# A change to a kernel

A Trainium2 kernel in raw Bass. Each change is traced through the code before it is run; then its result is given, and at the end why.

## The inputs

The reference program's inputs, by name, type and shape:

~~~text
x: float32 [16, 100, 512]
ctx_2048: float32 [16, 361, 512]
mask_BxS2_ik0: int32 [16, 361]
L0_xattn_ln1_w: float32 [512]
L0_xattn_ln1_b: float32 [512]
L0_xattn_ln2_w: float32 [512]
L0_xattn_ln2_b: float32 [512]
L0_xattn_maa_x: float32 [512]
L0_xattn_maa_w: float32 [512]
L0_xattn_maa_k: float32 [512]
L0_xattn_maa_v: float32 [512]
L0_xattn_maa_r: float32 [512]
L0_xattn_maa_g: float32 [512]
L0_xattn_maa_w1: float32 [512, 160]
L0_xattn_maa_w2: float32 [5, 32, 512]
L0_xattn_time_decay: float32 [512]
L0_xattn_decay_w1: float32 [512, 64]
L0_xattn_decay_w2: float32 [64, 512]
L0_xattn_faaaa: float32 [32, 16, 1]
L0_xattn_Wr: float32 [512, 512]
L0_xattn_Wk: float32 [512, 512]
L0_xattn_Wv: float32 [512, 512]
L0_xattn_Wg: float32 [512, 512]
L0_xattn_Wo: float32 [512, 512]
L0_xattn_gn_w: float32 [512]
L0_xattn_gn_b: float32 [512]
L0_xattn_fmaa_k: float32 [512]
L0_xattn_fmaa_r: float32 [512]
L0_xattn_fWk: float32 [512, 512]
L0_xattn_fWr: float32 [512, 512]
L0_xattn_fWv: float32 [512, 512]
L1_xattn_q_w: float32 [512, 512]
L1_xattn_q_b: float32 [512]
L1_xattn_kv_w: float32 [512, 1024]
L1_xattn_kv_b: float32 [1024]
L1_xattn_out_w: float32 [512, 512]
L1_xattn_out_b: float32 [512]
L1_xattn_postnorm_w: float32 [512]
L1_xattn_mlp_w1: float32 [512, 2048]
L1_xattn_mlp_b1: float32 [2048]
L1_xattn_mlp_w2: float32 [2048, 512]
L1_xattn_mlp_b2: float32 [512]
~~~

## The kernel

This version passes the check below. Parts that the changes do not touch are left out, as marked.

~~~python
from contextlib import ExitStack
import numpy as np
import concourse.bass as bass
from concourse import mybir
F32 = mybir.dt.float32
F32R = mybir.dt.float32r
I32 = mybir.dt.int32
ALU = mybir.AluOpType
ACT = mybir.ActivationFunctionType
P = 128
SEQS, LEN, C = 16, 100, 512
CTX = 361
CT = C // P
GROUPS = 4
GB = SEQS // GROUPS
GT = GB * LEN
TOK = SEQS * LEN
RH, RS = 32, 16
HPT = P // RS
MIX, MIXR = 5, 32
DECR = 64
AH, AD = 16, 32
KEYS = CTX + LEN
KT_N = 4
KT_W = 116
# ... lines 26 to 33 left out
MIX_ORDER = [1, 2, 3, 4, 0]
# ... lines 35 to 42 left out
VECS = ["ln1_w", "ln1_b", "ln2_w", "ln2_b", "maa_x", "maa_w", "maa_k", "maa_v", "maa_r", "maa_g",
        "time_decay", "faaaa", "gn_w", "gn_b", "fmaa_k", "fmaa_r", "q_b", "k_b", "v_b", "out_b",
        "postnorm_w", "mlp_b2"]
NVEC = len(VECS) * CT + FT
def spread(ap, axis, n):
    a = ap.unsqueeze(axis)
    return a.broadcast_to(list(a.shape[:axis]) + [n] + list(a.shape[axis + 1:]))
class Signal:
    def __init__(self, nc, ctx, name, per=1):
        self.sem, self.per = ctx.enter_context(nc.semaphore(name)), per
    def at(self, turn, k=None):
        k = self.per if k is None else k
        return turn * self.per + k
class Memory:
    def __init__(self, nc):
        self.nc, self.word = nc, 0
    def at(self, word):
        self.word = word
    def lay(self, name, shape, dt=F32):
# ... lines 62 to 65 left out
        return t[tuple(slice(None) for _ in shape)]
# ... lines 67 to 72 left out
class Results:
    def __init__(self, nc, ctx, name, banks, readers):
        self.banks, self.readers = banks, list(readers.values())
        self.order = {key: i for i, key in enumerate(readers)}
        n = len(banks)
        self.full = [Signal(nc, ctx, f"{name}{b}_full", len(self.readers[b::n])) for b in range(n)]
    def bank(self, key):
        return self.banks[self.order[key] % len(self.banks)]
    def claim(self, eng, turn, key):
        i, n = self.order[key], len(self.banks)
        if i >= n:
            signal, k = self.readers[i - n]
            eng.wait_ge(signal.sem, signal.at(turn, k))
        else:
            signal, _ = self.readers[i::n][-1]
            eng.wait_ge(signal.sem, signal.at(turn, 0))
        return self.banks[i % n]
    def filled(self, ins, key):
        ins.then_inc(self.full[self.order[key] % len(self.banks)].sem, 1)
# ... lines 92 to 96 left out
def rwkv_perceiver(nc, xT, ctxT, mask, edgeT, s0T, vecs, w_mix1, w_mix2, w_dec1, w_dec2, w_kvrg,
                   w_off, w_q, w_kv, w_out, w_mlp1, w_mlp2, heads, heads_sum, heads_back, out):
    with ExitStack() as ctx:
# ... lines 100 to 113 left out
        rstd = sb("rstd", [P, GT])
# ... lines 115 to 119 left out
        mix1 = sb("mix1", [P, CT, MIX * MIXR])
# ... lines 121 to 127 left out
        ext = sb("ext", [P, CT, GB, LEN + 1])
        edge_sb = sb("edge_sb", [P, CT, GB])
        mixed_s = [mem.split(f"mixed{j}", [P, CT, GT]) for j in range(1, MIX)]
        mixed_w = tile_ct("mixed_w")
        rec_out = sb("rec_out", [P, MIX, CT, GT])
        k_sb, v_sb, r_sb, w_sb, g_sb = (rec_out[:, n] for n in range(MIX))
# ... lines 134 to 144 left out
        x_in3 = tile_ct("x_in3")
        ext3 = sb("ext3", [P, CT, GB, LEN + 1])
        edge3 = sb("edge3", [P, CT, GB])
        shift3 = tile_ct("shift3")
        half_2_at = mem.word
        xr_s, xk_s, kk_s = (mem.split(n, [P, CT, GT]) for n in ("xr", "xk", "kk"))
# ... lines 151 to 175 left out
        q_raw = [tile_ct(f"q_raw{p}", LEN) for p in range(2)]
        q_hi, q_lo = ([tile_ct(f"{n}{p}", LEN, F32R) for p in range(2)] for n in ("q_hi", "q_lo"))
        mask_f = [sb(f"mask_f{p}", [P, KPAD]) for p in range(2)]
        probs = [sb(f"probs{t}", [P, KPAD]) for t in range(4)]
        pT_hi, pT_lo = ([sb(f"{n}{t}", [P, KT_N, LEN], F32R) for t in range(4)] for n in ("pT_hi", "pT_lo"))
        o_tok = sb("o_tok", [P, C])
        o_T = tile_ct("o_T", LEN)
# ... lines 183 to 200 left out
        def vcol(name, ct):
            i = VECS.index(name) * CT + ct
            return vec[:, i:i + 1]
        def bias1(m):
            return vec[:, len(VECS) * CT + m:len(VECS) * CT + m + 1]
        def by_seq(ap):
            return ap.rearrange("p (b l) -> p b l", b=GB)
        def group_cols(dram, g):
            return dram[:, :, bass.ds(g * GT, GT)].rearrange("c p n -> p c n")
        def sig(name, per=1):
            return Signal(nc, ctx, name, per)
# ... lines 212 to 230 left out
        mixx_ready = sig("mixx_ready", CT)
        mix_rank, mix_t_hi, mix_t_lo = (sig(n, 2) for n in ("mix_rank", "mix_t_hi", "mix_t_lo"))
        mix2_hi, mix2_lo = sig("mix2_hi", 2), sig("mix2_lo", 2)
        mix_scaled = sig("mix_scaled", MIX * CT)
        mixed_ready = sig("mixed_ready", MIX)
        mixed_hi = sig("mixed_hi", MIX - 1)
        mixed_lo = sig("mixed_lo", MIX - 1)
        dec_rank = sig("dec_rank")
        dec_exp = sig("dec_exp", CT)
# ... lines 240 to 247 stand in the diff
        pick_set = sig("pick_set")
        tile_in = [sig(f"tile_in{ct}") for ct in range(CT)]
        v_hi_set, v_lo_set = sig("v_hi_set", CT), sig("v_lo_set", CT)
        vals_full = sig("vals_full", UNITS)
        start_state = sig("start_state", UNITS)
        outer_ready = sig("outer_ready", UNITS)
        scanned = sig("scanned", UNITS)
        weighed = sig("weighed", UNITS)
        summed = sig("summed", UNITS)
# ... lines 257 to 264 left out
        y_centred = sig("y_centred", CT)
        y_square = sig("y_square", CT)
        y_std = sig("y_std")
        y_rstd = sig("y_rstd")
        y_scaled = sig("y_scaled", CT)
        y_gated = sig("y_gated", CT)
        y_hi_set, y_lo_set = sig("y_hi_set", CT), sig("y_lo_set", CT)
        x2_ready = sig("x2_ready", CT)
        centred3 = sig("centred3")
# ... lines 274 to 284 stand in the diff
        kk_hi_set, kk_lo_set = sig("kk_hi_set", CT), sig("kk_lo_set", CT)
        ff_ready = sig("ff_ready", CT)
        x3_ready = sig("x3_ready", CT)
        x3_hi_set, x3_lo_set = sig("x3_hi_set"), sig("x3_lo_set")
        q_ready = sig("q_ready", CT)
        x3_stored, q_stored = sig("x3_stored"), sig("q_stored")
        readers = {("ymean", ct): (y_centred, ct + 1) for ct in range(CT)} | {"yvar": (y_std, 1)}
        readers |= {("yback", ct): (y_scaled, ct + 1) for ct in range(CT)}
        readers |= {("o", ct): (x2_ready, ct + 1) for ct in range(CT)}
        readers |= {"mean2": (centred3, 1), "var2": (std3, 1)}
        r1 = Results(nc, ctx, "r1_", bank[0:3], readers)
        readers = {(n, ct): (done, ct + 1) for n, done in (("fr", rr_ready), ("fk", relu_ready), ("fv", ff_ready), ("q", q_ready))
                   for ct in range(CT)}
        r2 = Results(nc, ctx, "r2_", bank[3:7], readers)
# ... lines 299 to 348 left out
        loads = [
            (vec, vecs), (mix1, rows(w_mix1)), (mix2a_s[2], w_mix2[0:P, :]), (mix2b_s[2], w_mix2[P:MIX * MIXR, :]),
# ... lines 351 to 355 left out
        def _(sp):
# ... lines 357 to 360 left out
            def store_rec(g):
                for n, ready in enumerate((k_ready, v_ready, r_ready, w_ready, g_ready)):
                    sp.wait_ge(ready.sem, ready.at(g))
# ... lines 364 to 376 left out
            sp.wait_ge(v_ready.sem, v_ready.at(GROUPS - 1))
# ... lines 378 to 381 left out
            for n, src in enumerate([w_off[m] for m in range(4)] + [w_q]):
# ... lines 383 to 398 left out
            def load_x3(g):
                sp.wait_ge(ext3_ready.sem, ext3_ready.at(g, 0))
                sp.dma_start(x_in3, group_cols(xT, g)).then_inc(x3_in.sem, 16)
# ... lines 402 to 407 left out
            def load_h(b):
                sp.dma_start(h_raw[:, :, 0:CTX], ctxT[bass.ds(b, 1)].rearrange("o c p n -> (o p) c n")).then_inc(h_in.sem, 16)
                sp.dma_start(h_raw[:, :, CTX:KEYS], x_mid[:, :, bass.ds(b * LEN, LEN)].rearrange("c p n -> p c n")).then_inc(h_in.sem, 16)
# ... lines 411 to 416 left out
            sp.wait_ge(xk_ready.sem, xk_ready.at(GROUPS - 1))
# ... lines 418 to 424 left out
            def load_q(b, p):
                sp.dma_start(q_raw[p], q_mid[:, :, bass.ds(b * LEN, LEN)].rearrange("c p n -> p c n")).then_inc(q_in[p].sem, 16)
                sp.dma_start(mask_i[p][0:LEN, :], mask[bass.ds(b, 1), :].broadcast_to([LEN, CTX])).then_inc(q_in[p].sem, 16)
# ... lines 428 to 432 left out
            def store_o(b, turn, k):
                sp.wait_ge(oT_ready.sem, oT_ready.at(turn, k))
                sp.dma_start(o_mid[:, :, bass.ds(b * LEN, LEN)].rearrange("c p n -> p c n"), o_T).then_inc(o_stored.sem, 16)
# ... lines 436 to 471 left out
        def _(pe):
            mm = nc.tensor.matmul
            pe.wait_ge(consts_set.sem, consts_set.per)
            def exact(ps, weights, moving, first, last):
                mm(ps, weights[0], moving[0], start=first, stop=False)
                mm(ps, weights[1], moving[0], start=False, stop=False)
                return mm(ps, weights[0], moving[1], start=False, stop=last)
            def project(res, g, key, w, ct, src):
                ps = res.claim(pe, g, key)
                cols = slice(ct * P, (ct + 1) * P)
                for kt in range(CT):
                    last = exact(ps[:, 0:GT], (w[0][:, kt, cols], w[1][:, kt, cols]), (src[0][:, kt, :], src[1][:, kt, :]), kt == 0, kt == CT - 1)
                res.filled(last, key)
# ... lines 485 to 492 left out
                    last = mm(bank[6][:, 0:GT], mean_ones, scratch[:, kt, :], start=kt == 0, stop=kt == CT - 1)
                last.then_inc(var_full.sem, 1)
            def projections(g, first, last_group):
                pe.wait_ge(mixx_ready.sem, mixx_ready.at(g))
                for key, lo, hi in (("rank4", 0, P), ("rank1", P, MIX * MIXR)):
                    ps = ra.claim(pe, g, key)
                    for kt in range(CT):
                        last = mm(ps[0:hi - lo, 0:GT], mix1[:, kt, lo:hi], scratch[:, kt, :], start=kt == 0, stop=kt == CT - 1)
                    ra.filled(last, key)
# ... lines 502 to 515 stand in the diff
                    pe.wait_ge(mixed_lo.sem, mixed_lo.at(g, n + 1))
                    if n == 2:
                        pe.wait_ge(mixed_ready.sem, mixed_ready.at(g))
                        ps = ra.claim(pe, g, "dec1")
                        for kt in range(CT):
                            last = mm(ps[0:DECR, 0:GT], dec1[:, kt, :], mixed_w[:, kt, :], start=kt == 0, stop=kt == CT - 1)
                        ra.filled(last, "dec1")
                        if not last_group:
                            var_1(g + 1)
                    if n == 3:
                        pe.wait_ge(dec_rank.sem, dec_rank.at(g))
                        for ct in range(CT):
                            ps = ra.claim(pe, g, ("dec2", ct))
# ... lines 529 to 534 stand in the diff
            var_1(0)
            pe.wait_ge(loaded.sem, ALL_LOADED)
            projections(0, True, False)
            with pe.Fori(1, GROUPS - 1) as g:
                projections(g, False, False)
            projections(GROUPS - 1, False, True)
            pe.wait_ge(w_ready.sem, w_ready.at(GROUPS - 1))
            pe.wait_ge(g_ready.sem, g_ready.at(GROUPS - 1))
            pe.wait_ge(pick_set.sem, 1)
            def recurrence(g, u, first):
                if u < UNITS:
# ... lines 546 to 550 left out
                    for i in range(4):
                        rows_i = slice(32 * i, 32 * i + 32)
# ... lines 553 to 578 left out
            def y_mean(g):
                pe.wait_ge(yg_in.sem, 32 * g + 32)
                for ct in range(CT):
                    ps = r1.claim(pe, g, ("ymean", ct))
                    r1.filled(mm(ps[:, 0:GT], block_ones, y_s[2][:, ct, :], start=True, stop=True), ("ymean", ct))
            def y_var(g):
                ps = r1.claim(pe, g, "yvar")
# ... lines 586 to 588 left out
                r1.filled(last, "yvar")
            def y_back(g):
                pe.wait_ge(y_rstd.sem, y_rstd.at(g))
                for ct in range(CT):
                    ps = r1.claim(pe, g, ("yback", ct))
                    r1.filled(mm(ps[:, 0:GT], heads_back_sb[:, ct, :], rstd[0:RH, :], start=True, stop=True), ("yback", ct))
# ... lines 595 to 600 left out
            def mean_2(g):
                pe.wait_ge(x2_ready.sem, x2_ready.at(g))
                ps = r1.claim(pe, g, "mean2")
                for kt in range(CT):
                    last = mm(ps[:, 0:GT], mean_ones, x2[:, kt, :], start=kt == 0, stop=kt == CT - 1)
                r1.filled(last, "mean2")
            def var_2(g):
                pe.wait_ge(square3.sem, square3.at(g))
                ps = r1.claim(pe, g, "var2")
                for kt in range(CT):
                    last = mm(ps[:, 0:GT], mean_ones, squares[:, kt, :], start=kt == 0, stop=kt == CT - 1)
                r1.filled(last, "var2")
            def channel_mixing(g, n):
# ... lines 614 to 626 stand in the diff
                    y_back(n)
                if g is not None:
                    pe.wait_ge(kk_lo_set.sem, kk_lo_set.at(g))
                    for ct in range(CT):
                        project(r2, g, ("fv", ct), w_off_s[3], ct, kk_s)
                if n is not None:
                    y_project(n)
                    mean_2(n)
                if g is not None:
# ... lines 636 to 651 left out
            def make_kv(i, p, n, kts):
# ... lines 653 to 657 left out
                for kt in kts:
                    h = (h_hi[p][:, kt, :], h_lo[p][:, kt, :])
                    if n < CT:
                        cols = slice(n * P, (n + 1) * P)
                        last = exact(ps[:, 0:KPAD], (w_k[0][:, kt, cols], w_k[1][:, kt, cols]), h, kt == 0, kt == CT - 1)
                    else:
                        cols = slice((n - CT) * KT_W, (n - CT + 1) * KT_W)
                        last = exact(ps[0:KT_W, :], (h[0][:, cols], h[1][:, cols]), (w_v[0][:, kt, :], w_v[1][:, kt, :]), kt == 0, kt == CT - 1)
# ... lines 666 to 669 left out
            def attend(i, t, first, last):
                p, h = divmod(t, AH)
                if t < PAIR:
# ... lines 673 to 675 left out
                    ct, rows_h = h // 4, slice(AD * (h % 4), AD * (h % 4) + AD)
                    if t >= 2 or not first:
                        pe.wait_ge(s_masked.sem, s_masked.at(i, t - 1))
                    exact(bank[t % 2][0:LEN, 0:KPAD], (q_hi[p][rows_h, ct, :], q_lo[p][rows_h, ct, :]),
# ... lines 680 to 683 left out
                if runs(x, first):
# ... lines 685 to 687 left out
                    for k in range(KT_N):
                        done = nc.tensor.transpose(bank[2 + x % 2][0:KT_W, k * LEN:(k + 1) * LEN], probs[x % 4][0:LEN, k * KT_W:(k + 1) * KT_W], ident[0:LEN, 0:LEN])
                    done.then_inc(t_full.sem, 1)
                x = t - PV_LAG
                if runs(x, first):
# ... lines 693 to 700 left out
                    ps = bank[5 - h_x // (AH // 2)][0:LEN, h_x % (AH // 2) * 2 * AD:(h_x % (AH // 2) + 1) * 2 * AD]
                    for k in range(KT_N):
                        mm(ps, pT_hi[x % 4][0:KT_W, k, :], v_all[b % 2][0:KT_W, k, h_x].rearrange("p s d -> p (s d)"), start=k == 0, stop=False)
                        done = mm(ps[:, 0:AD], pT_lo[x % 4][0:KT_W, k, :], v_all[b % 2][0:KT_W, k, h_x, 0, :], start=False, stop=k == KT_N - 1)
                    done.then_inc(pv_done.sem, 1)
                if h == 5 and runs((p - 1) * AH, first):
                    pe.wait_ge(o_ready.sem, o_ready.at(i, p))
                    for ct in range(CT):
                        done = nc.tensor.transpose(bank[4][:, ct * LEN:(ct + 1) * LEN], o_tok[0:LEN, ct * P:(ct + 1) * P], ident[0:LEN, 0:LEN])
                    done.then_inc(oT_full.sem, 1)
# ... lines 711 to 719 left out
            def project_out(g):
                pe.wait_ge(attn_in.sem, 32 * g + 32)
                for ct in range(CT):
                    ps = rf.claim(pe, g, ("o", ct))
                    for kt in range(CT):
                        last = mm(ps[:, 0:GT], w_o[:, kt, ct * P:(ct + 1) * P], attn[:, kt, :], start=kt == 0, stop=kt == CT - 1)
                    rf.filled(last, ("o", ct))
            def mean_square(g):
                pe.wait_ge(sq_ready.sem, sq_ready.at(g))
                ps = rf.claim(pe, g, "ms")
                for kt in range(CT):
                    last = mm(ps[:, 0:GT], mean_ones, square_c[:, kt, :], start=kt == 0, stop=kt == CT - 1)
                rf.filled(last, "ms")
            def mlp(g, first, last_group):
                pe.wait_ge(mid_lo_set.sem, mid_lo_set.at(g))
                for f in range(FT + 2):
                    if f < FT:
                        c, cols = f // CT, slice(f % CT * P, (f % CT + 1) * P)
# ... lines 738 to 740 left out
                        for kt in range(CT):
                            last = exact(bank[4 + f % 2][:, 0:GT], (w_1[c][0][:, kt, cols], w_1[c][1][:, kt, cols]),
                                         (mid_hi[:, kt, :], mid_lo[:, kt, :]), kt == 0, kt == CT - 1)
                        last.then_inc(hid_full.sem, 1)
                    if f >= 2:
# ... lines 746 to 749 left out
                        for ct in range(CT):
                            if e == 0:
                                pe.wait_ge(out_ready.sem, out_ready.at(g, 0))
                            cols = slice(ct * P, (ct + 1) * P)
                            last = exact(bank[ct][:, 0:GT], (w_2[e // CT][0][:, e % CT, cols], w_2[e // CT][1][:, e % CT, cols]),
                                         (hid_hi[e % 4], hid_lo[e % 4]), e == 0, e == FT - 1)
                        last.then_inc(hid_used.sem, 1)
                    if not last_group and f == 3:
                        project_out(g + 1)
                    if not last_group and f == 7:
# ... lines 760 to 767 left out
        def _(act):
# ... lines 769 to 778 left out
            def affine_1(g):
                act.wait_ge(mixed_ready.sem, mixed_ready.at(g, 0))
                af(ext[:, :, :, 0], edge_sb, ACT.Copy).then_inc(ext_ready.sem, 1)
                act.wait_ge(normed.sem, normed.at(g))
                for ct in range(CT):
                    af(ext[:, ct, :, 1:LEN + 1], by_seq(xa[:, ct, :]), ACT.Identity,
                       bias=vcol("ln1_b", ct), scale=vcol("ln1_w", ct)).then_inc(ext_ready.sem, 1)
            def evict(g, name, dst, fn, ready):
                for ct in range(CT):
                    ps = ra.take(act, g, (name, ct))
                    af(dst[:, ct, :], ps[:, 0:GT], fn).then_inc(ready.sem, 1)
            def projections(g, first, last_group):
                ps = ra.take(act, g, "rank4")
                af(mix_t4_s[2], ps[:, 0:GT], ACT.Tanh).then_inc(mix_rank.sem, 1)
                ps = ra.take(act, g, "rank1")
                af(mix_t1_s[2], ps[0:MIXR, 0:GT], ACT.Tanh).then_inc(mix_rank.sem, 1)
# ... lines 795 to 808 stand in the diff
                ps = ra.take(act, g, "dec1")
                af(dec_t, ps[0:DECR, 0:GT], ACT.Tanh).then_inc(dec_rank.sem, 1)
                if not last_group:
                    std_1(g + 1)
                evict(g, "r", r_sb, ACT.Copy, r_ready)
                if not last_group:
                    affine_1(g + 1)
                for ct in range(CT):
                    ps = ra.take(act, g, ("dec2", ct))
                    af(mixed_w[:, ct, :], ps[:, 0:GT], ACT.Exp, bias=vcol("time_decay", ct)).then_inc(dec_exp.sem, 1)
                for ct in range(CT):
                    act.wait_ge(dec_exp.sem, dec_exp.at(g, ct + 1))
                    af(by_seq(w_sb[:, ct, :])[:, :, 1:LEN], by_seq(mixed_w[:, ct, :])[:, :, 0:LEN - 1],
# ... lines 822 to 827 left out
            for w in (mix2a_s, mix2b_s):
                af(w[0], w[2], ACT.Copy).then_inc(mix2_hi.sem, 1)
# ... lines 830 to 834 left out
            af(pick_r, pick, ACT.Copy).then_inc(pick_set.sem, 1)
            def high_v(g, ct, used):
                act.wait_ge(tile_in[ct].sem, 32 * g + 32)
                act.wait_ge(vals_full.sem, used)
                af(v_hi2[ct % 2], rec_in[ct][:, 1, :], ACT.Copy).then_inc(v_hi_set.sem, 1)
            def recurrence(g, u, first, last):
# ... lines 841 to 844 left out
                af(ring[u % RING].rearrange("p j (b l) -> p j b l", b=GB)[:, :, :, 0], s0_in[ct][:, q], ACT.Copy).then_inc(start_state.sem, 1)
# ... lines 846 to 855 left out
            for n in range(5):
                await_weights(act, "off", n)
                af(w_off_s[n][0], w_off_s[n][2], ACT.Copy).then_inc(off_hi.sem, 1)
# ... lines 859 to 862 left out
            def channel_mixing(g, n):
# ... lines 864 to 874 left out
                if g is not None:
                    for ct in range(CT + 1):
# ... lines 877 to 879 left out
                        if ct > 0:
                            act.wait_ge(kk_ready.sem, kk_ready.at(g, ct))
                            af(kk_s[0][:, ct - 1, :], kk_s[2][:, ct - 1, :], ACT.Copy).then_inc(kk_hi_set.sem, 1)
                if n is None:
                    for m, w in enumerate((w_k, w_v)):
                        await_weights(act, "kv", m)
                        af(w[0], w[2], ACT.Copy).then_inc(kv_w_hi.sem, 1)
                if n is not None:
                    for ct in range(CT):
                        act.wait_ge(y_gated.sem, y_gated.at(n, ct + 1))
                        af(y_s[0][:, ct, :], y_s[2][:, ct, :], ACT.Copy).then_inc(y_hi_set.sem, 1)
                if g is not None:
                    act.wait_ge(x3_ready.sem, x3_ready.at(g))
                    af(kk_s[0], x3_raw, ACT.Copy).then_inc(x3_hi_set.sem, 1)
                if n is not None:
                    act.wait_ge(centred3.sem, centred3.at(n))
                    af(squares, x_in3, ACT.Square).then_inc(square3.sem, 1)
                if g is not None:
                    act.wait_ge(q_stored.sem, 16 * g)
                    for ct in (0, 1):
                        ps = r2.take(act, g, ("q", ct))
                        af(q_out[:, ct, :], ps[:, 0:GT], ACT.Identity, bias=vcol("q_b", ct)).then_inc(q_ready.sem, 1)
                if n is not None:
                    ps = r1.take(act, n, "var2")
                    af(std, ps[:, 0:GT], ACT.Sqrt, bias=eps[:, 0:1]).then_inc(std3.sem, 1)
                if g is not None:
                    for ct in (2, 3):
                        ps = r2.take(act, g, ("q", ct))
                        af(q_out[:, ct, :], ps[:, 0:GT], ACT.Identity, bias=vcol("q_b", ct)).then_inc(q_ready.sem, 1)
# ... lines 909 to 921 stand in the diff
            channel_mixing(GROUPS - 1, None)
            def split_h(i, p, used):
                act.wait_ge(h_in.sem, 64 * i + 32 * p + 32)
                act.wait_ge(kv_full.sem, used)
                af(h_hi[p], h_raw, ACT.Copy).then_inc(h_hi_set.sem, 1)
            def split_q(i, p, used):
                act.wait_ge(q_in[p].sem, 32 * i + 32)
                act.wait_ge(s_full.sem, used)
                af(q_hi[p], q_raw[p], ACT.Copy).then_inc(q_hi_set.sem, 1)
            def high_kv(i, p, n):
                act.wait_ge(kv_full.sem, kv_full.at(i, p * 8 + n + 1))
                ps = bank[6 + n % 2]
                if n < CT:
                    af(kT_hi[p][:, n, :], ps[:, 0:KPAD], ACT.Identity, bias=vcol("k_b", n)).then_inc(kv_hi_set.sem, 1)
                else:
                    af(v_all[p][0:KT_W, n - CT, :, 0, :], ps[0:KT_W, :].rearrange("p (h d) -> p h d", h=AH), ACT.Copy).then_inc(kv_hi_set.sem, 1)
            def attend(i, t, first, last):
                p, h = divmod(t, AH)
                x = t - HI_LAG
                if runs(x, first):
# ... lines 942 to 944 left out
                    af(pT_hi[x % 4][0:KT_W, :, :], bank[2 + x % 2][0:KT_W, 0:KT_N * LEN].rearrange("p (k n) -> p k n", k=KT_N), ACT.Copy).then_inc(pT_hi_set.sem, 1)
                x = t - 1
                if runs(x, first):
                    b, h_x = divmod(x, AH)
                    act.wait_ge(s_masked.sem, s_masked.at(i, x + 1))
                    af(probs[x % 4][0:LEN, 0:KEYS], probs[x % 4][0:LEN, 0:KEYS], ACT.Exp, bias=row_max[0:LEN, h_x:h_x + 1], scale=-1.0,
                       accum_out=row_sum[b % 2][0:LEN, h_x:h_x + 1]).then_inc(p_ready.sem, 1)
# ... lines 952 to 959 left out
                if h == 6 and runs((p - 1) * AH, first):
# ... lines 961 to 963 left out
                    for ct in range(CT):
                        done = af(o_T[:, ct, :], bank[4][:, ct * LEN:(ct + 1) * LEN], ACT.Identity, bias=vcol("v_b", ct))
                    done.then_inc(oT_ready.sem, 1)
# ... lines 967 to 986 left out
            def high_w(n):
# ... lines 988 to 990 left out
                af(w[0], w[2], ACT.Copy).then_inc(mlp_w_hi.sem, 1)
            def high_mid(g):
                act.wait_ge(mid_ready.sem, mid_ready.at(g))
                act.wait_ge(hid_full.sem, hid_full.at(g, 0))
                af(mid_hi, mid, ACT.Copy).then_inc(mid_hi_set.sem, 1)
            def mlp(g, first, last_group):
                for f in range(FT):
# ... lines 998 to 1003 left out
                    if not last_group and f == 4:
                        norm_c(g + 1)
                    if not last_group and f == 8:
                        root_c(g + 1)
                if not last_group:
# ... lines 1009 to 1017 left out
        def _(pool):
            tt = nc.gpsimd.tensor_tensor
            with pool.Fori(0, GROUPS) as g:
                for n in range(MIX):
                    pool.wait_ge(mix_scaled.sem, mix_scaled.at(g, (n + 1) * CT))
                    m = (mixed_s[n][2] if n < MIX - 1 else mixed_w).rearrange("p c (b l) -> p c b l", b=GB)
                    tt(m, m, ext[:, :, :, 1:LEN + 1], ALU.add).then_inc(mixed_ready.sem, 1)
            def low_v(g, ct):
                pool.wait_ge(v_hi_set.sem, v_hi_set.at(g, ct + 1))
                tt(v_lo2[ct % 2], rec_in[ct][:, 1, :], v_hi2[ct % 2].bitcast(F32), ALU.subtract).then_inc(v_lo_set.sem, 1)
            def recurrence(g, last):
                for u in range(UNITS):
# ... lines 1030 to 1035 left out
                    tt(ring[u % RING], ring[u % RING], spread(rec_in[ct][:, 2, :], 1, 4), ALU.mult).then_inc(weighed.sem, 1)
# ... lines 1037 to 1040 left out
            with pool.Fori(0, GROUPS) as g:
                for ct in range(CT):
                    pool.wait_ge(relu_ready.sem, relu_ready.at(g, ct + 1))
                    tt(kk_s[2][:, ct, :], kk_s[2][:, ct, :], kk_s[2][:, ct, :], ALU.mult).then_inc(kk_ready.sem, 1)
            def split_h(i, p):
                pool.wait_ge(h_hi_set.sem, h_hi_set.at(i, p + 1))
                tt(h_lo[p], h_raw, h_hi[p].bitcast(F32), ALU.subtract).then_inc(h_lo_set.sem, 1)
            def split_q(i, p):
                pool.wait_ge(q_hi_set.sem, q_hi_set.at(i, p + 1))
                tt(q_lo[p], q_raw[p], q_hi[p].bitcast(F32), ALU.subtract).then_inc(q_lo_set.sem, 1)
# ... lines 1051 to 1062 left out
            with pool.Fori(0, GROUPS) as g:
                for f in range(FT):
                    pool.wait_ge(hid_ready.sem, hid_ready.at(g, f + 1))
                    pool.wait_ge(hid_used.sem, hid_used.at(g, max(f - 3, 0)))
                    tt(hid_hi[f % 4], hid[f % 4], one.broadcast_to([P, GT]), ALU.mult).then_inc(hid_hi_set.sem, 1)
        @block.vector
        def _(dve):
# ... lines 1070 to 1075 left out
            def token_shift(dst, src, done):
                v.tensor_tensor(dst.rearrange("p c (b l) -> p c b l", b=GB), src[:, :, :, 0:LEN], src[:, :, :, 1:LEN + 1], ALU.subtract).then_inc(done.sem, 1)
            def mix_in(dst, moved, src, w, done):
                for ct in range(CT):
                    v.scalar_tensor_tensor(by_seq(dst[:, ct, :]), by_seq(moved[:, ct, :]), vcol(w, ct), src[:, ct, :, 1:LEN + 1],
                                           ALU.mult, ALU.add).then_inc(done.sem, 1)
            def centre_1(g):
                dve.wait_ge(mean_full.sem, mean_full.at(g))
                v.tensor_tensor(xa, xa, spread(bank[7][:, 0:GT], 1, CT), ALU.subtract).then_inc(centred_ready.sem, 1)
            def norm_1(g):
                dve.wait_ge(std_ready.sem, std_ready.at(g))
                v.reciprocal(rstd, std).then_inc(rstd_ready.sem, 1)
                dve.wait_ge(rstd_ready.sem, rstd_ready.at(g))
                v.tensor_tensor(xa, xa, spread(rstd, 1, CT), ALU.mult).then_inc(normed.sem, 1)
                dve.wait_ge(ext_ready.sem, ext_ready.at(g))
                token_shift(shift, ext, shift_ready)
                dve.wait_ge(shift_ready.sem, shift_ready.at(g))
                mix_in(scratch, shift, ext, "maa_x", mixx_ready)
            def low_mixed(g, n):
                dve.wait_ge(mixed_hi.sem, mixed_hi.at(g, n + 1))
                v.tensor_tensor(mixed_s[n][1], mixed_s[n][2], mixed_s[n][0].bitcast(F32), ALU.subtract).then_inc(mixed_lo.sem, 1)
            def projections(g, first, last_group):
                for n, t in enumerate((mix_t4_s, mix_t1_s)):
                    dve.wait_ge(mix_t_hi.sem, mix_t_hi.at(g, n + 1))
# ... lines 1100 to 1105 stand in the diff
                        ps = ra.take(dve, g, ("mix", j, ct))
                        v.scalar_tensor_tensor(dst[:, ct, :], ps[:, 0:GT], vcol(VECS[5 + j], ct), shift[:, ct, :],
                                               ALU.add, ALU.mult).then_inc(mix_scaled.sem, 1)
                    if first and n < MIX - 1:
                        w = w_kvrg_s[n]
                        dve.wait_ge(kvrg_hi.sem, n + 1)
                        v.tensor_tensor(w[1], w[2], w[0].bitcast(F32), ALU.subtract).then_inc(kvrg_lo.sem, 1)
                    if n >= 2:
# ... lines 1114 to 1120 stand in the diff
            norm_1(0)
            for n, w in enumerate((mix2a_s, mix2b_s)):
                dve.wait_ge(mix2_hi.sem, n + 1)
                v.tensor_tensor(w[1], w[2], w[0].bitcast(F32), ALU.subtract).then_inc(mix2_lo.sem, 1)
            projections(0, True, False)
            with dve.Fori(1, GROUPS - 1) as g:
                projections(g, False, False)
            projections(GROUPS - 1, False, True)
            dve.wait_ge(g_ready.sem, g_ready.at(GROUPS - 1))
            def recurrence(g, u, first):
                ct, q = divmod(u, QUADS)
                if u < UNITS:
                    k, vals, r, w = (rec_in[ct][:, n, :] for n in range(4))
                    if q == 0:
# ... lines 1135 to 1137 left out
                        v.scalar_tensor_tensor(rk2[:, ct % 2, :], r, vcol("faaaa", ct), k, ALU.mult, ALU.mult).then_inc(rk_ready.sem, 1)
# ... lines 1139 to 1142 left out
                    v.tensor_tensor(states[:, :, :, 1:LEN], spread(by_seq(k)[:, :, 0:LEN - 1], 1, 4),
                                    ps_v.rearrange("p j (b l) -> p j b l", b=GB)[:, :, :, 0:LEN - 1], ALU.mult).then_inc(outer_ready.sem, 1)
                    dve.wait_ge(outer_ready.sem, outer_ready.at(g, u + 1))
                    dve.wait_ge(start_state.sem, start_state.at(g, u + 1))
                    for i in range(4):
                        row = ring[u % RING][:, i, :]
                        last = v.tensor_tensor_scan(row, w, row, 0.0, ALU.mult, ALU.add)
                    last.then_inc(scanned.sem, 1)
                    if q == 2:
                        dve.wait_ge(bonus_full.sem, bonus_full.at(g, ct + 1))
                        v.tensor_tensor(bonus2[:, ct % 2, :], bank[6 + ct % 2][:, 0:GT], vals, ALU.mult).then_inc(bonus_ready.sem, 1)
                c = ct - 1
                if q == 3 and (c >= 0 or not first):
# ... lines 1156 to 1159 left out
                    v.tensor_tensor(y_out[:, c % 2, :], bank[4 + c % 2][:, 0:GT], bonus2[:, c % 2, :], ALU.add).then_inc(y_ready.sem, 1)
# ... lines 1161 to 1169 left out
            def low_off(n):
                w = w_off_s[n]
                dve.wait_ge(off_hi.sem, n + 1)
                v.tensor_tensor(w[1], w[2], w[0].bitcast(F32), ALU.subtract).then_inc(off_lo.sem, 1)
            def channel_mixing(g, n):
                if n is not None:
                    for ct in range(CT):
                        ps = r1.take(dve, n, ("ymean", ct))
                        v.scalar_tensor_tensor(y_s[2][:, ct, :], ps[:, 0:GT], -1.0 / RS, y_s[2][:, ct, :], ALU.mult, ALU.add).then_inc(y_centred.sem, 1)
# ... lines 1179 to 1181 left out
                    v.reciprocal(rstd[0:RH, :], std[0:RH, :]).then_inc(y_rstd.sem, 1)
                    if g is None:
                        low_off(1)
                if g is not None:
                    for ct in range(CT):
                        dve.wait_ge(kk_hi_set.sem, kk_hi_set.at(g, ct + 1))
                        v.tensor_tensor(kk_s[1][:, ct, :], kk_s[2][:, ct, :], kk_s[0][:, ct, :].bitcast(F32), ALU.subtract).then_inc(kk_lo_set.sem, 1)
                if n is None:
                    for m, w in enumerate((w_k, w_v)):
                        dve.wait_ge(kv_w_hi.sem, m + 1)
                        v.tensor_tensor(w[1], w[2], w[0].bitcast(F32), ALU.subtract).then_inc(kv_w_lo.sem, 1)
                if n is not None:
                    for ct in range(CT):
                        ps = r1.take(dve, n, ("yback", ct))
                        v.scalar_tensor_tensor(y_s[2][:, ct, :], ps[:, 0:GT], vcol("gn_w", ct), y_s[2][:, ct, :], ALU.mult, ALU.mult).then_inc(y_scaled.sem, 1)
                    for ct in range(CT):
                        dve.wait_ge(y_scaled.sem, y_scaled.at(n, ct + 1))
                        v.scalar_tensor_tensor(y_s[2][:, ct, :], y_s[2][:, ct, :], vcol("gn_b", ct), gate[:, ct, :], ALU.add, ALU.mult).then_inc(y_gated.sem, 1)
                    for ct in range(CT):
                        dve.wait_ge(y_hi_set.sem, y_hi_set.at(n, ct + 1))
                        v.tensor_tensor(y_s[1][:, ct, :], y_s[2][:, ct, :], y_s[0][:, ct, :].bitcast(F32), ALU.subtract).then_inc(y_lo_set.sem, 1)
                    if g is None:
                        low_off(2)
                if g is not None:
                    for ct in range(CT):
                        ps = r2.take(dve, g, ("fv", ct))
                        dve.wait_ge(rr_ready.sem, rr_ready.at(g, ct + 1))
                        v.tensor_tensor(rr[:, ct, :], ps[:, 0:GT], rr[:, ct, :], ALU.mult).then_inc(ff_ready.sem, 1)
                    dve.wait_ge(x3_stored.sem, 16 * g)
                    for ct in range(CT):
                        dve.wait_ge(ff_ready.sem, ff_ready.at(g, ct + 1))
                        v.tensor_tensor(x3_raw[:, ct, :], x2[:, ct, :], rr[:, ct, :], ALU.add).then_inc(x3_ready.sem, 1)
                    dve.wait_ge(x3_hi_set.sem, x3_hi_set.at(g))
                    v.tensor_tensor(kk_s[1], x3_raw, kk_s[0].bitcast(F32), ALU.subtract).then_inc(x3_lo_set.sem, 1)
                if n is not None:
                    dve.wait_ge(x3_in.sem, 32 * n + 32)
                    for ct in range(CT):
                        ps = r1.take(dve, n, ("o", ct))
                        v.tensor_tensor(x2[:, ct, :], ps[:, 0:GT], x_in3[:, ct, :], ALU.add).then_inc(x2_ready.sem, 1)
                    dve.wait_ge(x2_ready.sem, x2_ready.at(n))
                    ps = r1.take(dve, n, "mean2")
                    v.tensor_tensor(x_in3, x2, spread(ps[:, 0:GT], 1, CT), ALU.subtract).then_inc(centred3.sem, 1)
                    if g is None:
                        low_off(3)
                        low_off(4)
# ... lines 1227 to 1241 stand in the diff
            channel_mixing(GROUPS - 1, None)
            dve.wait_ge(x3_stored.sem, 16 * GROUPS)
            dve.wait_ge(q_stored.sem, 16 * GROUPS)
            v.memset(h_raw[:, :, KEYS:KPAD], 0.0).then_inc(pads_set.sem, 1)
            for p in range(2):
                v.memset(mask_f[p][:, CTX:KPAD], 0.0).then_inc(pads_set.sem, 1)
            for t in range(4):
                v.memset(probs[t][:, KEYS:KPAD], 0.0).then_inc(pads_set.sem, 1)
            dve.wait_ge(pads_set.sem, pads_set.per)
            def low_kv(i, p, n):
                dve.wait_ge(kv_hi_set.sem, kv_hi_set.at(i, p * 8 + n + 1))
                ps = bank[6 + n % 2]
                if n < CT:
                    v.scalar_tensor_tensor(kT_lo[p][:, n, :], ps[:, 0:KPAD], vcol("k_b", n), kT_hi[p][:, n, :].bitcast(F32),
                                           ALU.add, ALU.subtract).then_inc(kv_done.sem, 1)
                else:
                    v.tensor_tensor(v_all[p][0:KT_W, n - CT, :, 1, :], ps[0:KT_W, :].rearrange("p (h d) -> p h d", h=AH),
                                    v_all[p][0:KT_W, n - CT, :, 0, :].bitcast(F32), ALU.subtract).then_inc(kv_done.sem, 1)
            for n in range(8):
                low_kv(0, 0, n)
            def mask_scores(i, p):
                dve.wait_ge(q_in[p].sem, 32 * i + 32)
                v.tensor_scalar(mask_f[p][0:LEN, 0:CTX], mask_i[p][0:LEN, :], 0.0, MASKED, ALU.is_equal, ALU.mult).then_inc(mask_ready.sem, 1)
            def attend(i, t, first, last):
                p, h = divmod(t, AH)
                if t < PAIR:
# ... lines 1268 to 1273 left out
                    v.tensor_tensor_reduce(out=probs[t % 4][0:LEN, 0:KEYS], in0=bank[t % 2][0:LEN, 0:KEYS], in1=mask_f[p][0:LEN, 0:KEYS],
                                           scale=-1.0 / AD, scalar=3.0e38, op0=ALU.add, op1=ALU.min,
                                           accum_out=row_max[0:LEN, h:h + 1]).then_inc(s_masked.sem, 1)
# ... lines 1277 to 1281 left out
                if h == 4 and runs((p - 1) * AH, first):
# ... lines 1283 to 1286 left out
                    heads_o = o_tok[0:LEN, :].rearrange("p (h d) -> p h d", h=AH)
                    v.tensor_tensor(heads_o, heads_o, spread(row_inv[0:LEN, :], 2, AD), ALU.mult).then_inc(o_ready.sem, 1)
                x = t - LO_LAG
                if runs(x, first):
                    dve.wait_ge(pT_hi_set.sem, pT_hi_set.at(i, x + 1))
                    v.tensor_tensor(pT_lo[x % 4][0:KT_W, :, :], bank[2 + x % 2][0:KT_W, 0:KT_N * LEN].rearrange("p (k n) -> p k n", k=KT_N),
                                    pT_hi[x % 4][0:KT_W, :, :].bitcast(F32), ALU.subtract).then_inc(pT_ready.sem, 1)
# ... lines 1294 to 1299 left out
                if h == 2 and runs((p - 1) * AH, first):
                    dve.wait_ge(p_ready.sem, p_ready.at(i, p * AH))
                    v.reciprocal(row_inv[0:LEN, :], row_sum[(p - 1) % 2][0:LEN, :]).then_inc(inv_ready.sem, 1)
            def sum_heads(half, i, k):
                parts = bank[5 - half][0:LEN, :].rearrange("p (h s d) -> p h s d", h=AH // 2, s=2)
                dst = o_tok[0:LEN, half * C // 2:(half + 1) * C // 2].rearrange("p (h d) -> p h d", h=AH // 2)
                v.tensor_copy(dst, parts[:, :, 0, :]).then_inc(o_copied.sem, 1)
                dve.wait_ge(o_copied.sem, o_copied.at(i, k))
                v.tensor_tensor(dst, dst, parts[:, :, 1, :], ALU.add).then_inc(o_summed.sem, 1)
# ... lines 1309 to 1317 left out
            def residual(g):
                dve.wait_ge(attn_in.sem, 32 * g + 32)
                for ct in range(CT):
                    ps = rf.take(dve, g, ("o", ct))
                    v.scalar_tensor_tensor(mid[:, ct, :], ps[:, 0:GT], vcol("out_b", ct), res_in[:, ct, :], ALU.add, ALU.add).then_inc(resid_ready.sem, 1)
            def norm_c(g):
                dve.wait_ge(cstd_ready.sem, cstd_ready.at(g))
                v.reciprocal(rstd, std).then_inc(crstd_ready.sem, 1)
                dve.wait_ge(crstd_ready.sem, crstd_ready.at(g))
                for ct in range(CT):
                    v.scalar_tensor_tensor(mid[:, ct, :], mid[:, ct, :], vcol("postnorm_w", ct), rstd, ALU.mult, ALU.mult).then_inc(mid_ready.sem, 1)
            def low_mid(g):
                dve.wait_ge(mid_hi_set.sem, mid_hi_set.at(g))
                v.tensor_tensor(mid_lo, mid, mid_hi.bitcast(F32), ALU.subtract).then_inc(mid_lo_set.sem, 1)
            def mlp(g, first, last_group):
                for f in range(FT):
                    if first and f % CT == 0:
                        for n in (f // CT * 2, f // CT * 2 + 1):
                            w = w_1[n // 2] if n % 2 == 0 else w_2[n // 2]
                            dve.wait_ge(mlp_w_hi.sem, n + 1)
                            v.tensor_tensor(w[1], w[2], w[0].bitcast(F32), ALU.subtract).then_inc(mlp_w_lo.sem, 1)
                    dve.wait_ge(hid_hi_set.sem, hid_hi_set.at(g, f + 1))
                    v.tensor_tensor(hid_lo[f % 4], hid[f % 4], hid_hi[f % 4].bitcast(F32), ALU.subtract).then_inc(hid_lo_set.sem, 1)
                    if not last_group and f == 3:
                        residual(g + 1)
                    if not last_group and f == 8:
                        norm_c(g + 1)
                if not last_group:
# ... lines 1346 to 1348 left out
                for ct in range(CT):
                    v.scalar_tensor_tensor(res_out[:, ct, :], bank[ct][:, 0:GT], vcol("mlp_b2", ct), res_out[:, ct, :], ALU.add, ALU.add).then_inc(out_ready.sem, 1)
# ... lines 1351 to 1366 left out
    for ct in range(CT):
# ... lines 1368 to 1370 left out
def kernel(**inputs):
# ... lines 1372 to 1393 left out
    arrays = {
# ... lines 1395 to 1397 left out
        "w_mix1": l0["maa_w1"], "w_mix2": l0["maa_w2"].reshape(MIX * MIXR, C),
# ... lines 1399 to 1412 left out
    return np.ascontiguousarray(got.reshape(C, SEQS, LEN).transpose(1, 2, 0))
~~~

## The check

Each version is built for the chip and then run in the instruction-level simulator with its race detector on. The run must end, and the outputs must be finite and agree with the reference within bounds. A version can fail by a data race, a semaphore race, a deadlock, NaN or inf, wrong values, a read of memory that it has not written, or a refusal by the build. The simulator fills memory that was never written with NaN and refuses most reads of bytes that still belong to an earlier tile.

## Change 1, to the kernel above

~~~diff
--- before.py
+++ after.py
@@ -240,8 +240,10 @@
         k_ready, v_ready, r_ready, w_ready, g_ready = (sig(f"{n}_ready", CT) for n in "kvrwg")
         rec_stored = sig("rec_stored")
         readers = {"rank4": (mix_rank, 1), "rank1": (mix_rank, 2)}
-        readers |= {("mix", j, ct): (mix_scaled, n * CT + ct + 1) for n, j in enumerate(MIX_ORDER) for ct in range(CT)}
-        readers |= {("k", ct): (k_ready, ct + 1) for ct in range(CT)} | {("v", ct): (v_ready, ct + 1) for ct in range(CT)}
+        readers |= {("mix", j, ct): (mix_scaled, n * CT + ct + 1) for n, j in enumerate(MIX_ORDER[:3]) for ct in range(CT)}
+        for n, name, ready in ((3, "k", k_ready), (4, "v", v_ready)):
+            for ct in range(CT):
+                readers |= {(name, ct): (ready, ct + 1), ("mix", MIX_ORDER[n], ct): (mix_scaled, n * CT + ct + 1)}
         readers |= {"dec1": (dec_rank, 1)} | {("r", ct): (r_ready, ct + 1) for ct in range(CT)}
         readers |= {("dec2", ct): (dec_exp, ct + 1) for ct in range(CT)} | {("g", ct): (g_ready, ct + 1) for ct in range(CT)}
         ra = Results(nc, ctx, "ra", bank[0:5], readers)
@@ -274,11 +276,11 @@
         square3 = sig("square3")
         std3 = sig("std3")
         rstd3 = sig("rstd3")
-        normed3 = sig("normed3")
+        normed3 = sig("normed3", CT)
         ext3_ready = sig("ext3_ready", CT + 1)
-        shift3_ready = sig("shift3_ready")
+        shift3_ready = sig("shift3_ready", CT)
         xr_ready, xk_ready = sig("xr_ready", CT), sig("xk_ready", CT)
-        xrk_hi, xrk_lo = sig("xrk_hi", 2), sig("xrk_lo", 2)
+        xrk_hi, xrk_lo = sig("xrk_hi", 2 * CT), sig("xrk_lo", 2 * CT)
         rr_ready = sig("rr_ready", CT)
         relu_ready = sig("relu_ready", CT)
         kk_ready = sig("kk_ready", CT)
@@ -502,14 +504,16 @@
                 if first:
                     pe.wait_ge(mix2_lo.sem, mix2_lo.per)
                 pe.wait_ge(mix_t_lo.sem, mix_t_lo.at(g))
-                for j in MIX_ORDER:
+                def mix(j, ct):
                     rows_j = slice(MIXR * (j % 4), MIXR * (j % 4) + MIXR)
                     w, t = (mix2a_s, mix_t4_s) if j < 4 else (mix2b_s, mix_t1_s)
-                    for ct in range(CT):
-                        ps = ra.claim(pe, g, ("mix", j, ct))
-                        cols = slice(ct * P, (ct + 1) * P)
-                        ra.filled(exact(ps[:, 0:GT], (w[0][rows_j, cols], w[1][rows_j, cols]), (t[0][rows_j, :], t[1][rows_j, :]), True, True),
-                                  ("mix", j, ct))
+                    ps = ra.claim(pe, g, ("mix", j, ct))
+                    cols = slice(ct * P, (ct + 1) * P)
+                    ra.filled(exact(ps[:, 0:GT], (w[0][rows_j, cols], w[1][rows_j, cols]), (t[0][rows_j, :], t[1][rows_j, :]), True, True),
+                              ("mix", j, ct))
+                for j in MIX_ORDER[:3]:
+                    for ct in range(CT):
+                        mix(j, ct)
                 for n, name in enumerate("kvrg"):
                     if first:
                         pe.wait_ge(kvrg_lo.sem, n + 1)
@@ -529,6 +533,8 @@
                             ra.filled(mm(ps[:, 0:GT], dec2[:, ct * P:(ct + 1) * P], dec_t, start=True, stop=True), ("dec2", ct))
                     for ct in range(CT):
                         project(ra, g, (name, ct), w_kvrg_s[n], ct, mixed_s[n])
+                        if n < 2:
+                            mix(MIX_ORDER[3 + n], ct)
                     if n == 0 and not last_group:
                         mean_1(g + 1)
             mean_1(0)
@@ -614,13 +620,13 @@
                 if n is not None:
                     y_mean(n)
                 if g is not None:
-                    pe.wait_ge(xrk_lo.sem, xrk_lo.at(g, 1))
+                    pe.wait_ge(xrk_lo.sem, xrk_lo.at(g, CT))
                     for ct in range(CT):
                         project(r2, g, ("fr", ct), w_off_s[1], ct, xr_s)
                 if n is not None:
                     y_var(n)
                 if g is not None:
-                    pe.wait_ge(xrk_lo.sem, xrk_lo.at(g, 2))
+                    pe.wait_ge(xrk_lo.sem, xrk_lo.at(g))
                     for ct in range(CT):
                         project(r2, g, ("fk", ct), w_off_s[2], ct, xk_s)
                 if n is not None:
@@ -795,14 +801,17 @@
                 for n, t in enumerate((mix_t4_s, mix_t1_s)):
                     act.wait_ge(mix_rank.sem, mix_rank.at(g, n + 1))
                     af(t[0], t[2], ACT.Copy).then_inc(mix_t_hi.sem, 1)
-                for n in range(MIX - 1):
+                def high_mixed(n):
                     if first:
                         await_weights(act, "kvrg", n)
                         af(w_kvrg_s[n][0], w_kvrg_s[n][2], ACT.Copy).then_inc(kvrg_hi.sem, 1)
                     act.wait_ge(mixed_ready.sem, mixed_ready.at(g, n + 1))
                     af(mixed_s[n][0], mixed_s[n][2], ACT.Copy).then_inc(mixed_hi.sem, 1)
+                for n in range(3):
+                    high_mixed(n)
                 act.wait_ge(rec_stored.sem, 80 * g)
                 evict(g, "k", k_sb, ACT.Copy, k_ready)
+                high_mixed(3)
                 if not last_group:
                     square_1(g + 1)
                 evict(g, "v", v_sb, ACT.Copy, v_ready)
@@ -909,13 +918,14 @@
                 if n is not None:
                     act.wait_ge(xk_ready.sem, xk_ready.at(n, 0))
                     af(ext3[:, :, :, 0], edge3, ACT.Copy).then_inc(ext3_ready.sem, 1)
-                    act.wait_ge(normed3.sem, normed3.at(n))
-                    for ct in range(CT):
+                    for ct in range(CT):
+                        act.wait_ge(normed3.sem, normed3.at(n, ct + 1))
                         af(ext3[:, ct, :, 1:LEN + 1], by_seq(x_in3[:, ct, :]), ACT.Identity,
                            bias=vcol("ln2_b", ct), scale=vcol("ln2_w", ct)).then_inc(ext3_ready.sem, 1)
                     for m, (x_s, ready) in enumerate(((xr_s, xr_ready), (xk_s, xk_ready))):
-                        act.wait_ge(ready.sem, ready.at(n))
-                        af(x_s[0], x_s[2], ACT.Copy).then_inc(xrk_hi.sem, 1)
+                        for ct in range(CT):
+                            act.wait_ge(ready.sem, ready.at(n, ct + 1))
+                            af(x_s[0][:, ct, :], x_s[2][:, ct, :], ACT.Copy).then_inc(xrk_hi.sem, 1)
             channel_mixing(None, 0)
             with act.Fori(0, GROUPS - 1) as g:
                 channel_mixing(g, g + 1)
@@ -1100,6 +1110,8 @@
                     v.tensor_tensor(t[1], t[2], t[0].bitcast(F32), ALU.subtract).then_inc(mix_t_lo.sem, 1)
                 for n, j in enumerate(MIX_ORDER):
                     dst = mixed_s[n][2] if n < MIX - 1 else mixed_w
+                    if n == MIX - 1 and not last_group:
+                        centre_1(g + 1)
                     if n == MIX - 1:
                         dve.wait_ge(w_ready.sem, w_ready.at(g, 0))
                     for ct in range(CT):
@@ -1114,7 +1126,6 @@
                         low_mixed(g, n - 2)
                 low_mixed(g, 3)
                 if not last_group:
-                    centre_1(g + 1)
                     norm_1(g + 1)
             centre_1(0)
             dve.wait_ge(loaded.sem, ALL_LOADED)
@@ -1227,15 +1238,25 @@
                     dve.wait_ge(std3.sem, std3.at(n))
                     v.reciprocal(rstd, std).then_inc(rstd3.sem, 1)
                     dve.wait_ge(rstd3.sem, rstd3.at(n))
-                    v.tensor_tensor(x_in3, x_in3, spread(rstd, 1, CT), ALU.mult).then_inc(normed3.sem, 1)
-                    dve.wait_ge(ext3_ready.sem, ext3_ready.at(n))
-                    token_shift(shift3, ext3, shift3_ready)
-                    dve.wait_ge(shift3_ready.sem, shift3_ready.at(n))
-                    mix_in(xr_s[2], shift3, ext3, "fmaa_r", xr_ready)
-                    mix_in(xk_s[2], shift3, ext3, "fmaa_k", xk_ready)
-                    for m, x_s in enumerate((xr_s, xk_s)):
-                        dve.wait_ge(xrk_hi.sem, xrk_hi.at(n, m + 1))
-                        v.tensor_tensor(x_s[1], x_s[2], x_s[0].bitcast(F32), ALU.subtract).then_inc(xrk_lo.sem, 1)
+                    for ct in range(CT):
+                        v.tensor_tensor(x_in3[:, ct, :], x_in3[:, ct, :], rstd, ALU.mult).then_inc(normed3.sem, 1)
+                    def mix3(x_s, ct, w, done):
+                        v.scalar_tensor_tensor(by_seq(x_s[2][:, ct, :]), by_seq(shift3[:, ct, :]), vcol(w, ct), ext3[:, ct, :, 1:LEN + 1],
+                                               ALU.mult, ALU.add).then_inc(done.sem, 1)
+                    def low3(x_s, m, ct):
+                        dve.wait_ge(xrk_hi.sem, xrk_hi.at(n, m * CT + ct + 1))
+                        v.tensor_tensor(x_s[1][:, ct, :], x_s[2][:, ct, :], x_s[0][:, ct, :].bitcast(F32), ALU.subtract).then_inc(xrk_lo.sem, 1)
+                    for ct in range(CT):
+                        dve.wait_ge(ext3_ready.sem, ext3_ready.at(n, ct + 2))
+                        v.tensor_tensor(by_seq(shift3[:, ct, :]), ext3[:, ct, :, 0:LEN], ext3[:, ct, :, 1:LEN + 1], ALU.subtract).then_inc(shift3_ready.sem, 1)
+                        dve.wait_ge(shift3_ready.sem, shift3_ready.at(n, ct + 1))
+                        mix3(xr_s, ct, "fmaa_r", xr_ready)
+                    for ct in range(CT):
+                        low3(xr_s, 0, ct)
+                    for ct in range(CT):
+                        mix3(xk_s, ct, "fmaa_k", xk_ready)
+                    for ct in range(CT):
+                        low3(xk_s, 1, ct)
             channel_mixing(None, 0)
             with dve.Fori(0, GROUPS - 1) as g:
                 channel_mixing(g, g + 1)
~~~

### Trace

**Step 1. The hunks.**
1. `readers` of `ra` (banks 0 to 4): the order of keys becomes 12 mixes, then k/mix(4) pairs, then v/mix(0) pairs.
2. `normed3` and `shift3_ready` become per CT; `xrk_hi` and `xrk_lo` become 8 per group.
3. PE: a helper `mix(j, ct)`; only three mix rounds come first.
4. PE: `mix(MIX_ORDER[3 + n], ct)` after each k and v projection.
5. PE channel mixing: waits at CT and at the full count.
6. ACT: `high_mixed(3)` moves behind `evict(g, "k", ...)`.
7. ACT: `ext3` and the xr/xk high copies go per ct.
8. DVE: `centre_1(g + 1)` moves ahead of the last mix round (n=4).
9. DVE: normalisation, shift, mixing and low parts of block 3 go per ct.

**Step 2. Does the PE fill banks in the order of the new keys?** The indices are rank4 0, rank1 1, mixes 2–13, k0 14, mix(4,0) 15, k1 16, up to mix(4,3) 21; v0 22, mix(0,0) 23, up to 29; dec1 30, r 31–34, dec2 35–38, g 39–42. The total is 43, as before (2+20+8+1+4+4+4). The PE issues `project(... (name, ct) ...)` and then `mix(...)`, so k0, mix(4,0), k1 and so on, matching. `full` of each bank therefore rises in key order. The tail (38–42) is unchanged, so the `i < n` claims of the next group wait on the same final readers as before.

**Step 3. Do the reader counts still match?** mix(4,ct) carries n=3, hence 13..16 of `mix_scaled`; mix(0,ct) carries 17..20. DVE runs n=0..4 over MIX_ORDER, with mixes the only increments, so the counts are right. ACT alone increments `k_ready` and `v_ready`. One semaphore, one engine: no foreign increment can satisfy these waits.

**Step 4. Can the interleaved banks deadlock in the k phase?** k0 (14) claims behind index 9, mix(2,3) (n=1); mix(4,0) behind 10, k1 behind 11, mix(4,1) behind 12, k2 behind 13: all first-three-round mixes, read by DVE. mix(4,2) (19) waits on k0, read by ACT. ACT reaches evict k after `high_mixed(0..2)`, needing `mixed_ready` 3, hence `mix_scaled` 12. DVE delivers that in n=2. k3 (20) waits on mix(4,0), which DVE takes at n=3, before any wait on ACT in that round. k's own gate `mixed_lo.at(g, 1)` comes from `low_mixed(0)` at the end of n=2. Nothing circular here.

**Step 5. Group 0, the weight splits.** DVE at n=3 takes four mixes and then waits `kvrg_hi` 4, which ACT now issues only in `high_mixed(3)`, after evict k. Does evict k need DVE past that wait? It needs k0..k3 from the PE, whose last DVE dependence is mix(4,0), taken before the wait. mix(4,3) (21) needs k1. So ACT gets through, issues `kvrg_hi` 4, then waits `mixed_ready` 4, which needs `mix_scaled` 16, already issued. DVE then does `low_mixed(1)`, opening v with `mixed_lo` 2. The order holds.

**Step 6. The v phase with `square_1`.** ACT runs `high_mixed(3)`, `square_1(g + 1)`, then evict v. mix(0,2) (27) waits on v0, so DVE's n=4 takes need ACT past `square_1`, which naturally needs centred data. Had `centre_1` stayed behind n=4, this would be a cycle; the diff puts it before: `if n == MIX - 1 and not last_group: centre_1(g + 1)`. `centre_1` waits `mean_full`, raised by `mean_1(g + 1)` which the PE issues after the k phase, before v. The k phase needs no take later than n=3. The SP load behind `mean_1` is left out; the printed old order already required that load before v. For the last group both `centre_1` and `square_1` are skipped. The chain advances.

**Step 7. After v.** dec1 (30) waits on mix(0,1); `mixed_lo` 3 comes from `low_mixed(2)` at the end of DVE n=4; `mixed_ready` 5 follows from Pool. `var_1(g + 1)` follows `square_1`, done by then. `affine_1` waits `normed` from `norm_1`, after `low_mixed(3)`, whose `mixed_hi` 4 was issued before evict v. `w_ready.at(g, 0)` concerns the previous group only. No wait points backward.

**Step 8. Are bytes overwritten early?** `xa` of g is last read by `affine_1(g)`, whose `ext_ready` precedes `mixx_ready` and all of group g's projections. `scratch` is written by `square_1` after ACT took both ranks, so its rank matmuls have completed. `mix_t` high and low are now read until the v phase; the next Tanh, `dec_t`'s, follows dec1's result, `mix_t`'s own follows the next rank result, and the Trainium skill says matmuls complete in program order on TensorE. `mixed_s[3][0]` is rewritten after mix(4,*) of g+1, behind the old g projection. Each `exact` in `mix` opens and closes its own group (`True, True`) in a claimed bank, so no accumulation is split.

**Step 9. Block 3 on DVE and ACT.** `normed3.at(n, ct + 1)` gates the `ext3` slice, and DVE waits `ext3_ready.at(n, ct + 2)`: for n=0, values 2,3,4,5, with 1 being the edge column, written first by the same engine. For n=3 the values are 17..20. `shift3_ready.at(n, ct + 1)` protects the DVE read of `shift3`, which is needed since a same-engine read-after-write wants a semaphore. `mix3` for xk reads slices already waited for.

**Step 10. Counts of the split.** ACT copies xr 0..3, then xk 0..3; DVE waits `m * CT + ct + 1`, 1..4 then 5..8. ACT's xr copies need `xr_ready`, all issued before the first `low3`; xk mixes follow low xr without needing ACT's xk. PE waits 8g+4 for xr and 8g+8 for xk. DVE increments `xrk_lo` in that order.

**Step 11. Reuse across groups.** Is `ext3` rewritten while xk still reads it? ACT waits `xk_ready.at(n, 0)` = 4n, after all old reads. `x_in3` is reloaded behind `ext3_ready.at(g, 0)`. The high copies of n=g+1 follow ACT's takes of q(g), which the PE issued after fr and fk; the low parts follow DVE's fv(g). The `x_s[2]` rewrite follows `low3`, which awaited ACT's copy. Shapes agree: `by_seq` of `[P, GT]` is `[P, 4, 100]`, as is `ext3[:, ct, :, 0:LEN]`.

**Step 12. Forecast.** No fault was found. The riskiest change is the interleaving through ACT's `square_1`, closed by `centre_1(g + 1)` ahead of n=4. The remaining doubt is the left-out load and `mean_1` waits. The version is expected to pass.

Verdict before the run: it passes the check (chance of passing: 88 in 100).

### Result

The version passed the check.

## Why change 1 passed

A near version deadlocked:

~~~text
DeadlockException: Deadlock detected!
simulate(): machine quiescent with 65 timeline(s) still parked — deadlock:
  core 0 I-11690: parked on SemWait { wait: SyncWait { sync_type: semaphore, id: 135, ant_name: Some("v_ready"), wait_mode: sem_ge_reg, wait_value: None, wait_reg: Some("SP_tmp_285") }, receive_overhead_ns: 0 }
  core 0 I-7260: parked on SemWait { wait: SyncWait { sync_type: semaphore, id: 115, ant_name: Some("centred_ready"), wait_mode: sem_ge_imm, wait_value: Some(2), wait_reg: None }, receive_overhead_ns: 8 }
[cut]
~~~

From that version to this one:

~~~diff
--- before.py
+++ after.py
@@ -1111,4 +1111,6 @@
                 for n, j in enumerate(MIX_ORDER):
                     dst = mixed_s[n][2] if n < MIX - 1 else mixed_w
+                    if n == MIX - 1 and not last_group:
+                        centre_1(g + 1)
                     if n == MIX - 1:
                         dve.wait_ge(w_ready.sem, w_ready.at(g, 0))
@@ -1125,5 +1127,4 @@
                 low_mixed(g, 3)
                 if not last_group:
-                    centre_1(g + 1)
                     norm_1(g + 1)
             centre_1(0)
~~~

Interleaving mix(0, ct) with v ties DVE's last mix round to ACT's v eviction. In `ra`'s order v0 is index 22 and mix(0,2) is 27. With five banks, that claim waits for v0's reader, `evict(g, "v", ...)`, which stands behind `square_1(g + 1)` on ACT.

In the near version `centre_1(g + 1)` followed the whole last round. DVE needed mix(0,2), the PE needed ACT to take v0, ACT needed `centred_ready`, and only DVE's later `centre_1` raises that. The message fits: one wait is parked on `centred_ready` at 2, the value for group 1, so the stall is in group 0's projections. I-7260 is likely `square_1`'s wait; its body is not printed. The wait on `v_ready` is the starved store side.

The passing version puts `if n == MIX - 1 and not last_group: centre_1(g + 1)` ahead of that round. Its input, `mean_1(g + 1)`, is issued by the PE after the k phase, whose claims need no take later than mix(4, ct) of round n=3. Before this change all mixes preceded k and v, so the old place was safe. The rule, that a bank's next claim waits for its earlier reader, comes from `Results.claim`; the message, which is cut, shows one wait of the cycle, and the repair, which moves only `centre_1`, bears out the rest.

On a chip. No chip run of this version is shown, and a pass in the simulator leaves that open.

The trace in hindsight. The forecast was right. Step 6 decided it: it named the cycle that would arise "Had `centre_1` stayed behind n=4" through mix(0,2) at 27 and v0 at 22, exactly what the near version ran into. The indices (43 keys, 27 - 5 = 22, 30 - 5 = 25, the block 3 values 17 to 20 and 8g+4, 8g+8) recount correctly. Step 6 rested on left-out lines for the load behind `mean_1`, and for `square_1`'s wait, taken as "naturally needs centred data"; step 8 relied on the same unseen body for `scratch`. The pass settles the load and `mean_1` doubt of step 12 for the simulator, and the near version's message supports the `centred_ready` wait.

To carry over. When matmul results of two readers are interleaved over a shared ring of PSUM banks, follow each claim back one ring length to its reader, and check that nothing queued ahead of that read waits on work which the other reader does only after the claimed result.
